# Three SAGE layers, graph attention and feed-forward block over an edge list

A Trainium2 kernel in raw Bass, and a series of changes to it. Each change is traced through the code, then its result is given.

The kernel normalises the node features, runs three SAGE layers, then one attention layer with 8 heads and a feed-forward block. Edges are handled in blocks of 512 and nodes in tiles of 128: `gpsimd` gathers rows by index into a ring of 7 slots, `vector` builds one-hot matrices, and `tensor` sums rows per node in PSUM by multiplying with them. The softmax finds its per-node maximum with segmented scans in both directions over views of one SBUF buffer, `arena`, whose bytes are reused from phase to phase. All five queues are written by hand, and semaphores with counts that run on across the five edge walks order them. `TOTAL` and `since` turn a position inside a walk into such a count.

## The inputs

The reference program's inputs, by name, type and shape:

~~~text
x: float32 [6250, 256]
src: int32 [100000]
dst: int32 [100000]
L0_gnn_W0_self: float32 [256, 256]
L0_gnn_W0_neigh: float32 [256, 256]
L0_gnn_b0: float32 [256]
L0_gnn_W1_self: float32 [256, 256]
L0_gnn_W1_neigh: float32 [256, 256]
L0_gnn_b1: float32 [256]
L0_gnn_W2_self: float32 [256, 256]
L0_gnn_W2_neigh: float32 [256, 256]
L0_gnn_b2: float32 [256]
L1_gnn_Wq: float32 [256, 256]
L1_gnn_bq: float32 [256]
L1_gnn_Wk: float32 [256, 256]
L1_gnn_bk: float32 [256]
L1_gnn_Wv: float32 [256, 256]
L1_gnn_bv: float32 [256]
L1_gnn_Wo: float32 [256, 256]
L1_gnn_bo: float32 [256]
L1_gnn_W1: float32 [256, 512]
L1_gnn_b1: float32 [512]
L1_gnn_W2: float32 [512, 256]
L1_gnn_b2: float32 [256]
L1_gnn_bn1_g: float32 [256]
L1_gnn_bn1_b: float32 [256]
L1_gnn_bn2_g: float32 [256]
L1_gnn_bn2_b: float32 [256]
~~~

## The kernel

This version passes the check below. Parts that the changes do not touch are left out, as marked.

~~~python
from contextlib import ExitStack
import concourse.bass as bass
from concourse import mybir
P = 128
ALU = mybir.AluOpType
ACT = mybir.ActivationFunctionType
AX = mybir.AxisListType
F32 = mybir.dt.float32
BF16 = mybir.dt.bfloat16
I32 = mybir.dt.int32
BIG = 1.0e30
EPS = 1e-5
SLOPE = 0.2
HEADS = 8
BJ = 4
BE = P * BJ
SLOTS = 7
AHEAD = 4
CHUNKS = 14
def gnn_kernel(nc, x, src, dst, sage_w, sage_b, Wq, bq, Wk, bk, Wv, bv, Wo, bo, W1, b1, W2, b2,
               bn1_g, bn1_b, bn2_g, bn2_b, out):
    N, D = x.shape
    E = src.shape[0]
    DF = W1.shape[1]
    C = D // HEADS
    KD, KF = D // P, DF // P
    NT = -(-N // P)
    NP = NT * P
    NL = N - (NT - 1) * P
    NB = -(-E // BE)
    EP = NB * BE
    VS = D + HEADS
    AUX = 2 * HEADS + 1
    CB = NB // CHUNKS
    CE = CB * BE
    CP = CHUNKS * HEADS
    COLS = NB * BJ
    BT = 4
    BN = BT * P
    BATCHES = NT // BT
    GO = 7
    ROUNDS = NB // SLOTS
    assert NB % SLOTS == 0 and NB % CHUNKS == 0 and KD == 2 and CP <= P
    assert NT % GO == 0 and BATCHES % 2 == 0 and NT - BATCHES * BT == 1
    def dram(name, shape, dt=F32):
        return nc.dram_tensor(name, shape, dt, kind="Internal").ap()
# ... lines 47 to 53 left out
    with ExitStack() as ctx:
        def sb(name, shape, dt=F32):
            return ctx.enter_context(nc.sbuf_tensor(name, shape, dt))
        def ps(name, shape):
            return ctx.enter_context(nc.psum_tensor(name, shape, F32))
        def sem(name):
            return ctx.enter_context(nc.semaphore(name))
        hN_words, ring_words = NT * D, SLOTS * BJ * VS
        T = CE + 2
# ... lines 63 to 74 left out
        alpha_t = arena[0:CP, 0:CE]
        fwd_t = arena[0:CP, T:T + CE]
        bwd_t = arena[0:CP, 2 * T:2 * T + CE]
        dst_t = arena[0:CP, 3 * T:4 * T].bitcast(I32)
        keep_t = arena[0:CP, 4 * T:4 * T + T // 2].bitcast(BF16)
        alpha_k = arena[:, T:T + COLS * HEADS].rearrange("p (k q) -> p k q", q=CP)
        max_e = arena[:, 2 * T:2 * T + COLS * HEADS].rearrange("p (k h) -> p k h", h=HEADS)
        o_se = 4 * T + T // 2
        s_src = arena[:, o_se:o_se + COLS * HEADS].rearrange("p (k h) -> p k h", h=HEADS)
        s_dst = arena[:, o_se + COLS * HEADS:o_se + 2 * COLS * HEADS].rearrange("p (k h) -> p k h", h=HEADS)
        aux_e = arena[:, 0:COLS * AUX].rearrange("p (k a) -> p k a", a=AUX)
        assert COLS * AUX <= 2 * T and x_rows_o + 7 * D <= o_se and ring_words <= 2 * COLS * HEADS
        h_cols = arena[:, o_late:o_late + hN_words].rearrange("p (t f n) -> p t f n", f=KD, n=P)
# ... lines 88 to 111 left out
        src_e = sb("src_e", [P, COLS + SLOTS * BJ], I32)
        dst_i = sb("dst_i", [P, COLS], I32)
        dst_e = sb("dst_e", [P, COLS])
        idx = sb("idx", [P, 2, SLOTS * BJ], I32)
        onehot = sb("onehot", [P, BJ, P])
        s_node = sb("s_node", [P, NT, HEADS])
        tile_block = sb("tile_block", [1, NT + 1], I32)
        need = sb("need", [1, NB + SLOTS], I32)
        NI = NB + SLOTS
        blocks_c = arena[:, o_se:o_se + NI]
        cmp_c = arena[:, o_se + NI:o_se + 2 * NI]
        starts_c, count_c, ones_c = (arena[:, o_se + 2 * NI + i:o_se + 2 * NI + i + 1] for i in range(3))
        need_f = arena[0:1, o_se + 3 * NI:o_se + 4 * NI]
        pads = arena[0:1, o_se + 4 * NI:o_se + 4 * NI + 3 * BE].bitcast(I32).rearrange("a (i e) -> a i e", e=BE)
        tiles3 = sb("tiles3", [P, 3 * D])
        mean, h_self, x_tile = (tiles3[:, i * D:(i + 1) * D] for i in range(3))
        lhs = sb("lhs", [P, 2 * KD, P])
        qk = sb("qk", [P, 2 * D])
        vs_tile = sb("vs_tile", [P, VS])
        small = sb("small", [P, 64])
# ... lines 132 to 146 left out
        def col(name, k):
            return cols[:, col_of[name][0] + k:col_of[name][0] + k + 1]
# ... lines 149 to 157 left out
        block = ctx.enter_context(nc.Block())
        def wait(eng, semaphore, value):
            if not isinstance(value, int) or value > 0:
                eng.wait_ge(semaphore, value)
        def first_and_rest(eng, n, body):
            body(0)
            with eng.Fori(1, n) as t:
                body(t)
        def pipeline(eng, n, depth, step):
            for t in range(depth):
                step(t)
            with eng.Fori(depth, n) as t:
                step(t)
            for t in range(n, n + depth):
                step(t)
        def there(t):
            return not isinstance(t, int) or 0 <= t < NT
        def apart(eng):
            eng.sem_inc(passed, 1)
        setup_dmas = []
# ... lines 178 to 187 left out
        CONSTS = 16 * len(setup_dmas)
        def setup_sync(sp):
            sp.dma_start(dst_ext[0:1, 1:1 + E].rearrange("a (r c) -> (a r) c", r=32),
                         dst.rearrange("(r c) -> r c", r=32)).then_inc(ext_in, 16)
            sp.dma_start(src_ext[0:1, 0:E].rearrange("a (r c) -> (a r) c", r=32),
                         src.rearrange("(r c) -> r c", r=32)).then_inc(ext_in, 16)
            norm_x_sync(sp)
            sp.wait_ge(pads_made, 3)
            sp.dma_start(dst_ext[0:1, 0:1], pads[:, 1, 0:1]).then_inc(ext_in, 16)
            sp.dma_start(dst_ext[0:1, 1 + EP:2 + EP], pads[:, 1, 0:1]).then_inc(ext_in, 16)
            sp.dma_start(dst_ext[0:1, 1 + E:1 + EP], pads[:, 0, 0:EP - E]).then_inc(ext_in, 16)
            sp.dma_start(src_ext[0:1, E:EP], pads[:, 2, 0:EP - E]).then_inc(ext_in, 16)
            sp.wait_ge(ext_in, 16 * 6)
            sp.dma_start(dst_i[:].rearrange("p (b j) -> p b j", j=BJ),
                         dst_ext[0:1, 1:1 + EP].rearrange("a (b p j) -> (a p) b j", p=P, j=BJ)).then_inc(edges_in, 16)
            sp.dma_start(src_e[:, 0:COLS].rearrange("p (b j) -> p b j", j=BJ),
                         src_ext[0:1, :].rearrange("a (b p j) -> (a p) b j", p=P, j=BJ)).then_inc(edges_in, 16)
            for to, of in setup_dmas:
                sp.dma_start(to, of).then_inc(const_in, 16)
        def setup_gpsimd(pool):
            pool.memset(pads[:, 0, :], NP).then_inc(pads_made, 1)
            pool.memset(pads[:, 1, :], -1).then_inc(pads_made, 1)
            pool.memset(pads[:, 2, :], 0).then_inc(pads_made, 1)
            pool.iota(iota_n[:], [[1, P]], 0, 0, allow_small_or_imprecise_dtypes=True).then_inc(consts_made, 1)
            pool.iota(part[:], [[0, 1]], 0, 1, allow_small_or_imprecise_dtypes=True).then_inc(consts_made, 1)
            pool.iota(tile_base[:], [[P, NT]], 0, 0, allow_small_or_imprecise_dtypes=True).then_inc(consts_made, 1)
            pool.iota(node_id[:], [[P, NT]], 0, 1, allow_small_or_imprecise_dtypes=True).then_inc(consts_made, 1)
            pool.memset(zero_l[:], 0.0).then_inc(consts_made, 1)
            pool.memset(zero_r[:], 0.0).then_inc(consts_made, 1)
            pool.memset(src_e[:, COLS:], 0).then_inc(consts_made, 1)
            pool.memset(ones_row[:], 1.0).then_inc(consts_made, 1)
            pool.memset(ring[:, :, D:D + 1], 1.0).then_inc(consts_made, 1)
            pool.memset(ones_c, 1.0).then_inc(consts_made, 1)
            pool.iota(starts_c, [[0, 1]], 0, P, allow_small_or_imprecise_dtypes=True).then_inc(consts_made, 1)
            pool.iota(blocks_c, [[1, NI]], -SLOTS, 0, allow_small_or_imprecise_dtypes=True).then_inc(consts_made, 1)
        NCONST = 12
        def setup_vector(dve):
            dve.wait_ge(consts_made, NCONST)
            dve.tensor_scalar(ident[:], iota_n[:], part[:, 0:1], None, ALU.is_equal).then_inc(ident_made, 1)
        def walk_tables_vector(dve):
            TC = NT + 1
            dve.wait_ge(edges_in, 32)
            step = [0]
            def link(ins):
                step[0] += 1
                ins.then_inc(walk_made, 1)
                dve.wait_ge(walk_made, step[0])
            link(dve.tensor_copy(dst_e[:], dst_i[:]))
            dve.wait_ge(walk_turned, 1)
            link(dve.tensor_scalar(cmp_c[0:TC, 0:NB], banks[0:TC, 7, 0:NB], starts_c[0:TC], None, ALU.is_lt))
            link(dve.tensor_reduce(count_c[0:TC], cmp_c[0:TC, 0:NB], AX.X, ALU.add))
            link(dve.tensor_scalar(count_c[0:TC], count_c[0:TC], -1.0, 0.0, ALU.add, ALU.max))
            link(dve.tensor_scalar(cmp_c[0:NT], blocks_c[0:NT], count_c[0:NT], None, ALU.is_ge))
            dve.wait_ge(walk_turned, 2)
            link(dve.tensor_copy(tile_block[:], banks[0:1, 6, 0:TC]))
            dve.wait_ge(walk_turned, 3)
            link(dve.tensor_tensor(need_f, banks[0:1, 5, 0:NI], blocks_c[0:1], ALU.add))
            link(dve.tensor_scalar(need_f, need_f, float(BJ), float(BJ), ALU.mult, ALU.add))
            assert step[0] == WALKED - 1
            dve.tensor_scalar(need[:], need_f, float(BJ), None, ALU.max).then_inc(walk_made, 1)
        WALKED = 9
        def walk_tables_tensor(pe):
            TC = NT + 1
            pe.wait_ge(consts_made, NCONST)
            pe.wait_ge(ident_made, 1)
            pe.wait_ge(walk_made, 1)
            pe.matmul(banks[0:TC, 7, 0:NB], ones_row[0:1, 0:TC], dst_e[0:1, 0:COLS:BJ], start=True, stop=True).then_inc(walk_turned, 1)
            pe.wait_ge(walk_made, 4)
            pe.matmul(banks[0:1, 6, 0:TC], count_c[0:TC], ident[0:TC, 0:TC], start=True, stop=True).then_inc(walk_turned, 1)
            pe.wait_ge(walk_made, 5)
            pe.matmul(banks[0:1, 5, 0:NI], ones_c[0:NT], cmp_c[0:NT], start=True, stop=True).then_inc(walk_turned, 1)
        ln_groups = [(t, min(t + 12, NT - 1)) for t in range(0, NT - 1, 12)]
        ln_groups[-1] = (ln_groups[-1][0], NT)
# ... lines 261 to 269 left out
        x_tiles = x[0:(NT - 1) * P, :].rearrange("(t p) d -> p t d", p=P)
        def norm_x_sync(sp):
            for g, (t0, t1) in enumerate(ln_groups):
                t1 = min(t1, NT - 1)
                sp.dma_start(h_nodes[:, t0:t1, :], x_tiles[:, t0:t1, :]).then_inc(ln_in[g], 16)
            sp.wait_ge(pad_zero, 1)
            sp.dma_start(h_nodes[0:NL, NT - 1, :], x[(NT - 1) * P:N, :]).then_inc(ln_in[-1], 16)
        def norm_x_vector(dve):
            dve.memset(h_nodes[:, NT - 1, :], 0.0).then_inc(pad_zero, 1)
            def fold(g):
# ... lines 280 to 283 left out
                dve.scalar_tensor_tensor(shift[:, t0:t1], bn2[:, t0:t1, 0], -1.0, rstd[:, t0:t1],
                                         ALU.mult, ALU.mult).then_inc(ln_fold, 1)
            for g, (t0, t1) in enumerate(ln_groups):
                dve.wait_ge(ln_in[g], 32 if t1 == NT else 16)
                for t in range(t0, t1):
                    dve.bn_stats(bn6[:, 0, t, :], h_nodes[:, t, :]).then_inc(ln_stats, 1)
# ... lines 290 to 292 left out
                dve.wait_ge(ln_aggr, t1)
                dve.tensor_scalar(rstd[:, t0:t1], bn2[:, t0:t1, 1], EPS, None, ALU.add).then_inc(ln_var, 1)
                if g:
                    fold(g - 1)
            fold(len(ln_groups) - 1)
        def norm_x_scalar(act):
            rows = tables[0].rearrange("(t p) d -> p t d", p=P)
            for g in range(len(ln_groups) + 1):
                if g < len(ln_groups):
                    t0, t1 = ln_groups[g]
                    act.wait_ge(ln_var, g + 1)
                    act.activation(rstd[:, t0:t1], rstd[:, t0:t1], ACT.Sqrt).then_inc(ln_sqrt, 1)
                if g:
                    t0, t1 = ln_groups[g - 1]
                    act.wait_ge(ln_fold, 2 * g)
                    for t in range(t0, t1):
                        act.activation(h_nodes[:, t, :], h_nodes[:, t, :], ACT.Relu, bias=shift[:, t:t + 1],
                                       scale=rstd[:, t:t + 1]).then_inc(ln_done, 1)
                    act.wait_ge(ln_done, t1)
                    act.dma_start(rows[:, t0:t1, :], h_nodes[:, t0:t1, :]).then_inc(stored0, 16)
        PAIRS = NB + NT - 1
        TOTAL = dict(staged=ROUNDS + 1, slots_free=AHEAD + NB, rows_ready=NB, onehot_used=BJ * PAIRS,
                     onehot_made=BJ * PAIRS, base_moved=NT, agg_done=NT, deg=2 * NT, mean_made=NT, self_made=NT,
                     turned=NT, lhs_made=NT, out_done=NT, h_made=NT, stored=16 * NT, landed=16 * BJ * ROUNDS)
        W = {n: sem(n) for n in TOTAL if n != "landed"}
# ... lines 318 to 320 left out
        def since(name, w, v):
            return v + w * TOTAL[name]
        def gathers(pool, w, table, width, may_fill):
            IR = SLOTS * BJ
            def stage_indices(first, half):
                pool.tensor_copy(idx[:, half, :], src_e[:, bass.ds(first, IR)]).then_inc(W["staged"], 1)
            if w:
                pool.wait_ge(W["staged"], since("staged", w, 0))
            stage_indices(0, 0)
            def rounds(i2):
                for half in range(2):
                    i = i2 * 2 + half
                    pool.wait_ge(W["staged"], since("staged", w, i + 1))
                    for s in range(SLOTS):
                        may_fill(i, s)
                        apart(pool)
                        for j in range(BJ):
                            k = s * BJ + j
                            pool.indirect_dma_start(ring[:, k, 0:width], None, table,
                                                    bass.IndirectOffsetOnAxis(idx[:, half, k:k + 1], 0)).then_inc(landed[s], 16)
                    stage_indices((i + 1) * IR, 1 - half)
            first_and_rest(pool, ROUNDS // 2, rounds)
        def pairs_of(eng, i):
            return eng.value_load(need[0:1, bass.ds(i, 1)], min_val=0, max_val=BJ * (NB + NT + 1))
        def relay(sp, w):
            sp.sem_inc(W["slots_free"], AHEAD)
            with sp.Fori(0, ROUNDS) as i:
                for s in range(SLOTS):
                    sp.wait_ge(W["onehot_used"], since("onehot_used", w, pairs_of(sp, i * SLOTS + s + AHEAD)))
                    sp.sem_inc(W["slots_free"], 1)
                    sp.wait_ge(landed[s], since("landed", w, (i + 1) * (16 * BJ)))
                    sp.sem_inc(W["rows_ready"], 1)
        def span(eng, t):
            b0 = eng.value_load(tile_block[0:1, bass.ds(t, 1)], min_val=0, max_val=NB - 1)
            b1 = eng.value_load(tile_block[0:1, bass.ds(t + 1, 1)], min_val=0, max_val=NB - 1)
            return b0, b1
        def base_and_span(dve, w, t):
            b0, b1 = span(dve, t)
            if w > 0 or not isinstance(t, int) or t > 0:
                dve.wait_ge(W["onehot_made"], since("onehot_made", w, (b0 + t) * BJ))
            dve.tensor_scalar(iota_t[:], iota_n[:], tile_base[:, bass.ds(t, 1)], None, ALU.add).then_inc(W["base_moved"], 1)
            return b0, b1
        def onehots(dve, w, t, b0, b1, behind_first=None):
            dve.wait_ge(W["base_moved"], since("base_moved", min(w, 3), t + 1))
            apart(dve)
            def of_block(b):
                for j in range(BJ):
                    dve.wait_ge(W["onehot_used"], since("onehot_used", w, (b + t) * BJ + j + 1))
                    dve.tensor_scalar(onehot[:, j, :], iota_t[:], dst_e[:, bass.ds(b * BJ + j, 1)], None,
                                      ALU.is_equal).then_inc(W["onehot_made"], 1)
            if behind_first is None:
                with dve.Fori(b0, b1 + 1) as b:
                    of_block(b)
            else:
                of_block(b0)
                behind_first()
                with dve.If(b0 < b1):
                    with dve.Fori(b0 + 1, b1 + 1) as b:
                        of_block(b)
        def sage_gpsimd(pool, l):
            pool.wait_ge(*((stored0, 16 * len(ln_groups)) if l == 0 else (W["stored"], l * TOTAL["stored"])))
            pool.wait_ge(consts_made, NCONST)
            pool.wait_ge(edges_in, 32)
            def may_fill(i, s):
                pool.wait_ge(W["slots_free"], since("slots_free", l, i * SLOTS + s + 1))
            gathers(pool, l, tables[l], D, may_fill)
        def sage_sync(sp, l):
            relay(sp, l)
        def sage_tensor(pe, l):
            if l == 0:
                walk_tables_tensor(pe)
                pe.wait_ge(walk_made, WALKED)
                pe.wait_ge(const_in, CONSTS)
                pe.sem_inc(W["onehot_used"], BJ)
            def sums(t):
# ... lines 396 to 414 left out
            def products(t):
                wait(pe, W["h_made"], since("h_made", l, t))
                pe.matmul(dense[:, 0:D], ones_row[:], b_sage[0:1, l, :], start=True, stop=False)
                pe.wait_ge(W["lhs_made"], since("lhs_made", l, t + 1))
# ... lines 419 to 421 left out
            def step(t):
                sums(t)
                turn(t)
                products(t)
# ... lines 426 to 461 left out
            def step(t):
                onehots(dve, l, t, *base_and_span(dve, l, t))
                means(t)
            def last_layer_step(t):
                def between():
                    if there(t - 4):
                        norm_fold_vector(dve, t - 4)
                    if there(t - 3):
                        residual(t - 3)
# ... lines 471 to 483 left out
            def own_rows(t):
                wait(act, W["turned"], since("turned", l, t))
                act.activation(h_self[:], h_nodes[:, t, :], ACT.Copy).then_inc(W["self_made"], 1)
# ... lines 487 to 490 left out
            def store(t):
                act.wait_ge(W["h_made"], since("h_made", l, t + 1))
                act.dma_start(to[t], h_nodes[:, t, :]).then_inc(W["stored"], 16)
            def step(t):
                own_rows(t)
                take_turned(t)
                act.wait_ge(W["out_done"], since("out_done", l, t + 1))
                apart(act)
                act.activation(h_nodes[:, t, :], dense[:, 0:D], ACT.Relu).then_inc(W["h_made"], 1)
                store(t)
# ... lines 501 to 506 left out
            def root_of(t):
                act.wait_ge(Q["var"], t + 1)
                act.activation(root, var_eps, ACT.Sqrt).then_inc(Q["sqrt"], 1)
# ... lines 510 to 530 left out
        Q = {n: sem(f"q_{n}") for n in ("var", "sqrt", "fold", "h_made", "turned", "lhs_made", "out_done",
# ... lines 532 to 566 left out
        def take_normed_scalar(act, t):
            act.wait_ge(Q["turned"], t + 1)
            wait(act, Q["out_done"], t)
            act.activation(lhs_q, tp_q[:, 0:KD, :], ACT.Copy).then_inc(Q["lhs_made"], 1)
        def values_out_scalar(act, t):
            act.wait_ge(Q["taken"], t + 1)
            act.wait_ge(Q["s_made"], t + 1)
            act.dma_start(vs_table.rearrange("(t p) d -> t p d", p=P)[t], vs_tile[:]).then_inc(Q["vs_out"], 16)
# ... lines 575 to 589 left out
        A = {n: sem(f"a_{n}") for n in ("s_taken", "zeroed", "sd_added",
# ... lines 591 to 593 left out
        VS_DONE = 16 * NT
        def gather_values_gpsimd(pool):
            pool.wait_ge(Q["vs_out"], VS_DONE)
            def may_fill(i, s):
                wait(pool, a_stored[s], i * 16)
                pool.wait_ge(A["s_taken"], i * SLOTS + s + 1)
# ... lines 600 to 613 left out
            def link(step, ins):
                ins.then_inc(scan_step, 1)
                dve.wait_ge(scan_step, step)
# ... lines 617 to 623 left out
        def gather_values_sync(sp):
            def one_round(i):
                for s in range(SLOTS):
                    b = i * SLOTS + s
                    sp.wait_ge(W["onehot_used"], since("onehot_used", 3, pairs_of(sp, b)))
                    sp.dma_start(dst_b[:, s, :], dst_ext[0:1, bass.ds(b * BE + 1, BE)].broadcast_to([P, BE])).then_inc(sp_in[s], 16)
                    if s > 0 or not isinstance(i, int):
                        sp.wait_ge(sp_in[s - 1], (i + 1) * 16 if s > 0 else i * 16)
                        sp.sem_inc(A["dst_ready"], 1)
            first_and_rest(sp, ROUNDS, one_round)
            sp.wait_ge(sp_in[SLOTS - 1], ROUNDS * 16)
            sp.sem_inc(A["dst_ready"], 1)
        def gather_values_scalar(act):
            act.sem_inc(A["s_taken"], SLOTS)
            with act.Fori(0, ROUNDS) as i:
                for s in range(SLOTS):
                    act.wait_ge(landed[s], since("landed", 3, (i + 1) * (16 * BJ)))
                    act.activation(s_src[:, bass.ds((i * SLOTS + s) * BJ, BJ), :], ring[:, s * BJ:(s + 1) * BJ, D:VS],
                                   ACT.Copy).then_inc(A["s_taken"], 1)
                    act.dma_start(v_edges[i * SLOTS + s].rearrange("p (j d) -> p j d", d=D),
                                  ring[:, s * BJ:(s + 1) * BJ, 0:D]).then_inc(a_stored[s], 16)
        def gather_values_vector(dve):
            dve.memset(s_dst[:], 0.0).then_inc(A["zeroed"], 1)
            dve.wait_ge(A["zeroed"], 1)
            dve.sem_inc(A["sd_added"], 1)
            with dve.Fori(0, NT) as t:
                b0, b1 = span(dve, t)
                dve.tensor_copy(small[:, 16:17], node_id[:, bass.ds(t, 1)]).then_inc(A["node_made"], 1)
                dve.wait_ge(A["node_made"], t + 1)
                apart(dve)
# ... lines 654 to 658 left out
                def add(b):
                    dve.wait_ge(W["onehot_used"], since("onehot_used", 3, (b + t) * BJ + 2 * BJ))
                    at_b = s_dst[:, bass.ds(b * BJ, BJ), :].rearrange("p k h -> p (k h)")
                    dve.tensor_tensor(at_b, at_b, aux_ps[:, 0:BJ * HEADS], ALU.add).then_inc(A["sd_added"], 1)
                dve.wait_ge(A["dst_ready"], b0 + 1)
                one_hots(b0, range(BJ))
                with dve.If(b0 < b1):
# ... lines 666 to 681 left out
        B = {n: sem(f"b_{n}") for n in ("step", "turned", "taken", "alpha", "scan", "row", "rowps",
                                        "colps", "max_made", "back", "back_taken", "args", "exps", "aux_made")}
        BG = CB
        def turn_bank(g):
            return banks[:, 5 + g % 2, :].rearrange("p (j n) -> p j n", n=P)
        def softmax_tensor(pe):
# ... lines 688 to 695 left out
                pe.wait_ge(B["scan"], d + 1)
                for k in range(3):
                    last = pe.transpose(aux_ps[0:1, k * CP:(k + 1) * CP], ccol[0:CP, k:k + 1], ident[0:CP, 0:CP])
                last.then_inc(B["rowps"], 1)
                pe.wait_ge(B["row"], d + 1)
                pe.matmul(dense2[0:CP, 0:1], crow[0:1, 5, :], ones_row[0:1, 0:1], start=True, stop=True).then_inc(B["colps"], 1)
            pe.wait_ge(B["max_made"], 1)
            for g in range(BG):
                if g >= 2:
                    pe.wait_ge(B["back_taken"], g - 1)
                for j in range(BJ):
                    last = pe.transpose(turn_bank(g)[:, j, 0:CP], fwd_t[:, g * BE + j:(g + 1) * BE:BJ], ident[0:CP, 0:CP])
                last.then_inc(B["back"], 1)
        def softmax_scalar(act):
            for g in range(BG):
                act.wait_ge(B["turned"], g + 1)
                act.activation(alpha_t[:, g * BE:(g + 1) * BE].rearrange("q (p j) -> q p j", j=BJ),
                               turn_bank(g)[0:CP, :, :].rearrange("q j p -> q p j"), ACT.Copy).then_inc(B["taken"], 1)
            for g in range(BG):
                act.wait_ge(B["back"], g + 1)
                to = max_e.rearrange("p (c k) h -> p k c h", c=CHUNKS)[:, g * BJ:(g + 1) * BJ]
                act.activation(to, turn_bank(g)[:, :, 0:CP].rearrange("p j (c h) -> p j c h", h=HEADS), ACT.Copy).then_inc(B["back_taken"], 1)
            act.wait_ge(B["args"], 1)
            act.activation(aux_e[:, :, HEADS:2 * HEADS], s_dst[:], ACT.Exp).then_inc(B["exps"], 1)
            act.wait_ge(B["args"], 2)
            act.activation(aux_e[:, :, 0:HEADS], s_src[:], ACT.Exp).then_inc(B["exps"], 1)
        def softmax_vector(dve):
            steps = [0]
            def link(ins):
                steps[0] += 1
                ins.then_inc(B["step"], 1)
                dve.wait_ge(B["step"], steps[0])
            dve.wait_ge(A["sd_added"], NB + NT)
            early = slice(0, (NB - CB) * BJ)
            dve.wait_ge(A["s_taken"], SLOTS + NB - CB)
            link(dve.tensor_tensor(s_src[:, early], s_src[:, early], s_dst[:, early], ALU.add))
            link(dve.scalar_tensor_tensor(s_src[:, early], s_src[:, early], SLOPE, s_src[:, early], ALU.mult, ALU.max))
            late = slice((NB - CB) * BJ, COLS)
            dve.wait_ge(A["s_taken"], SLOTS + NB)
            for s in range(SLOTS):
                dve.wait_ge(a_stored[s], 16 * ROUNDS)
            link(dve.tensor_tensor(s_src[:, late], s_src[:, late], s_dst[:, late], ALU.add))
            link(dve.scalar_tensor_tensor(s_src[:, late], s_src[:, late], SLOPE, s_src[:, late], ALU.mult, ALU.max))
            dve.tensor_copy(alpha_k.rearrange("p k (c h) -> p c k h", c=CHUNKS),
                            s_src.rearrange("p (c k) h -> p c k h", c=CHUNKS)).then_inc(B["alpha"], 1)
            link(dve.tensor_tensor(s_dst[:], s_dst[:], s_dst[:], ALU.add))
            link(dve.scalar_tensor_tensor(s_dst[:], s_dst[:], SLOPE, s_dst[:], ALU.mult, ALU.max))
            dve.wait_ge(B["taken"], BG)
            for d in range(2):
                if d == 0:
                    run, flip = fwd_t, slice(None)
                    keep, out_edge, in_edge = keep_t[:, 0:CE], slice(CE - 1, CE), keep_t[:, 0:1]
                else:
                    run, flip = bwd_t, slice(None, None, -1)
                    keep, out_edge, in_edge = keep_t[:, 1:CE + 1], slice(0, 1), keep_t[:, CE:CE + 1]
                link(dve.tensor_tensor_scan(run[:, flip], keep[:, flip], alpha_t[:, flip], -BIG, ALU.add, ALU.max))
                link(dve.tensor_copy(ccol[0:CP, 0:1], run[:, out_edge]))
                link(dve.tensor_copy(ccol[0:CP, 2:3], in_edge))
                dve.tensor_tensor(ccol[0:CP, 1:2], in_edge, same, ALU.add).then_inc(B["scan"], 1)
                dve.wait_ge(B["rowps"], d + 1)
                link(dve.tensor_copy(crow[0:1, 0:3, :].rearrange("a k (h c) -> a k h c", h=HEADS),
                                     aux_ps[0:1, 0:3 * CP].rearrange("a (k c h) -> a k h c", k=3, h=HEADS)))
                link(dve.tensor_tensor_scan(crow[0:1, 3, flip], crow[0:1, 1, flip], crow[0:1, 0, flip], -BIG, ALU.add, ALU.max))
                link(dve.memset(crow[0:1, 4, :], -BIG))
                to, of = (slice(1, CP), slice(0, CP - 1)) if d == 0 else (slice(0, CP - 1), slice(1, CP))
                link(dve.tensor_tensor(crow[0:1, 4, to], crow[0:1, 3, of], crow[0:1, 2, to], ALU.add))
                dve.tensor_copy(crow[0:1, 5, :].rearrange("a (c h) -> a h c", h=HEADS),
                                crow[0:1, 4, :].rearrange("a (h c) -> a h c", h=HEADS)).then_inc(B["row"], 1)
                dve.wait_ge(B["colps"], d + 1)
                link(dve.tensor_copy(ccol[0:CP, 4:5], dense2[0:CP, 0:1]))
                tmp = bwd_t if d == 0 else alpha_t
                link(dve.tensor_scalar(tmp, dst_t[:, 1:CE + 1], ends[d], -BIG, ALU.not_equal, ALU.mult))
                link(dve.scalar_tensor_tensor(run, tmp, ccol[0:CP, 4:5], run, ALU.add, ALU.max))
            dve.tensor_tensor(fwd_t, fwd_t, bwd_t, ALU.max).then_inc(B["max_made"], 1)
            dve.wait_ge(B["back_taken"], BG)
            link(dve.tensor_tensor(max_e[:], max_e[:], s_dst[:], ALU.max))
            dve.tensor_tensor(s_dst[:], s_dst[:], max_e[:], ALU.subtract).then_inc(B["args"], 1)
            dve.tensor_tensor(s_src[:], s_src[:], max_e[:], ALU.subtract).then_inc(B["args"], 1)
            link(dve.tensor_tensor(aux_e[:, :, 2 * HEADS], dst_i[:], dst_e[:], ALU.is_lt))
            dve.wait_ge(B["exps"], 1)
            own = aux_e[:, :, HEADS:2 * HEADS]
            dve.tensor_tensor(own, own, aux_e[:, :, 2 * HEADS:AUX].broadcast_to([P, COLS, HEADS]),
                              ALU.mult).then_inc(B["aux_made"], 1)
        C2 = {n: sem(f"c_{n}") for n in ("aux_there", "rows_ready", "agg_done", "agg_taken", "step", "attn_made", "v_in", "hln_in",
                                         "turned", "lhs_made", "out_done", "h_made", "stats")}
        late_in = sem("late_in")
        def weigh_sync(sp):
            sp.wait_ge(B["exps"], 2)
            for to, of in ((w_o, Wo), (w_1, W1), (w_2, W2)):
                sp.dma_start(to, of.rearrange("(k p) n -> p k n", p=P)).then_inc(late_in, 16)
            with sp.Fori(0, ROUNDS) as i:
                for s in range(SLOTS):
                    b = i * SLOTS + s
                    sp.wait_ge(W["onehot_used"], since("onehot_used", 4, pairs_of(sp, b)))
                    sp.dma_start(v_ring[:, s * BJ:(s + 1) * BJ, 0:D],
                                 v_edges[b].rearrange("p (j d) -> p j d", d=D)).then_inc(sp_in[s], 16)
        def weigh_gpsimd(pool):
            pool.wait_ge(B["aux_made"], 1)
            pool.wait_ge(B["exps"], 2)
            with pool.Fori(0, ROUNDS) as i:
                for s in range(SLOTS):
                    pool.wait_ge(sp_in[s], (i + 1) * 16 + 16 * ROUNDS)
                    apart(pool)
                    of_b = bass.ds((i * SLOTS + s) * BJ, BJ)
                    pool.tensor_copy(v_ring[:, s * BJ:(s + 1) * BJ, D:D + AUX], aux_e[:, of_b, :]).then_inc(C2["aux_there"], 1)
                    v = v_ring[:, s * BJ:(s + 1) * BJ, 0:D].rearrange("p j (h c) -> p j h c", h=HEADS)
                    w = aux_e[:, of_b, 0:HEADS].rearrange("p j (h o) -> p j h o", o=1)
                    pool.tensor_tensor(v, v, w.broadcast_to([P, BJ, HEADS, C]), ALU.mult).then_inc(C2["rows_ready"], 1)
        def weigh_tensor(pe):
            pe.wait_ge(late_in, 48)
            AW = D + AUX
            def step(t):
                if there(t):
                    b0, b1 = span(pe, t)
                    wait(pe, C2["agg_taken"], t)
                    pe.matmul(agg[:, 0:AW], zero_l[:], zero_r[:, 0:AW], start=True, stop=False)
                    with pe.Fori(b0, b1 + 1) as b:
                        pe.wait_ge(C2["aux_there"], b + 1)
                        apart(pe)
                        pe.wait_ge(C2["rows_ready"], b + 1)
                        for j in range(BJ):
                            pe.wait_ge(W["onehot_made"], since("onehot_made", 4, (b + t) * BJ + j + 1))
                            pe.matmul(agg[:, 0:AW], onehot[:, j, :], v_ring[:, (b % SLOTS) * BJ + j, :],
                                      start=False, stop=False).then_inc(W["onehot_used"], 1)
                    pe.matmul(agg[:, 0:AW], zero_l[:], zero_r[:, 0:AW], start=False, stop=True).then_inc(C2["agg_done"], 1)
                if there(t - 1):
                    pe.wait_ge(C2["attn_made"], t)
                    wait(pe, C2["lhs_made"], t - 1)
                    for k in range(KD):
                        last = pe.transpose(tp[:, k, :], mean[:, k * P:(k + 1) * P], ident[:])
                    last.then_inc(C2["turned"], 1)
                if there(t - 2):
                    pe.wait_ge(C2["lhs_made"], t - 1)
                    wait(pe, C2["h_made"], KD * (t - 2))
                    pe.wait_ge(C2["hln_in"], 16 * (t - 1))
                    for f in range(KD):
                        fs = slice(f * P, (f + 1) * P)
                        for k in range(KD):
                            pe.matmul(dense[:, fs], w_o[:, k, fs], lhs[:, k, :], start=k == 0, stop=False)
                        last = pe.matmul(dense[:, fs], h_self[:, fs], ident[:], start=False, stop=True)
                    last.then_inc(C2["out_done"], 1)
            pipeline(pe, NT, 2, step)
        def weigh_vector(dve):
            own, den = small[:, 8:16], small[:, 16:24]
            step = C2["step"]
            STEPS = 5
            def heads(a):
                return a.rearrange("p (h c) -> p h c", h=HEADS)
            def spread(a):
                return a.rearrange("p (h o) -> p h o", o=1).broadcast_to([P, HEADS, C])
            def attention(t):
                dve.wait_ge(C2["agg_taken"], t + 1)
                dve.tensor_scalar(own, sums[:, D + HEADS:D + 2 * HEADS], sums[:, D + 2 * HEADS:D + AUX], 1.0,
                                  ALU.subtract, ALU.add).then_inc(step, 1)
                dve.wait_ge(step, t * STEPS + 1)
                dve.tensor_tensor(den, sums[:, D:D + HEADS], own, ALU.add).then_inc(step, 1)
                dve.wait_ge(C2["v_in"], 16 * t + 16)
                dve.tensor_tensor(heads(x_tile[:]), heads(x_tile[:]), spread(own), ALU.mult).then_inc(step, 1)
                dve.wait_ge(step, t * STEPS + 2)
                dve.reciprocal(den, den).then_inc(step, 1)
                dve.wait_ge(step, t * STEPS + 4)
                dve.tensor_tensor(x_tile[:], x_tile[:], sums[:, 0:D], ALU.add).then_inc(step, 1)
                dve.wait_ge(step, t * STEPS + 5)
                wait(dve, C2["turned"], t)
                dve.tensor_tensor(heads(mean[:]), heads(x_tile[:]), spread(den), ALU.mult).then_inc(C2["attn_made"], 1)
            def tile_step(t):
                def between():
                    if there(t - 1):
                        attention(t - 1)
                    if there(t - 4):
                        dve.wait_ge(C2["h_made"], KD * (t - 3))
                        apart(dve)
                        tile_stats(dve, t - 4, C2["stats"])
                if there(t):
                    onehots(dve, 4, t, *base_and_span(dve, 4, t), behind_first=between)
                else:
                    between()
            pipeline(dve, NT, 4, tile_step)
        def tile_stats(dve, t, done):
            nodes = NL if isinstance(t, int) and t == NT - 1 else P
            for f in range(KD):
                dve.bn_stats(bn6[:, f, t, :], h_cols[:, t, f, 0:nodes]).then_inc(done, 1)
        def weigh_scalar(act):
            def step(t):
                if there(t):
                    wait(act, C2["attn_made"], t)
                    act.dma_start(x_tile[:], vs_table.rearrange("(t p) d -> t p d", p=P)[t, :, 0:D]).then_inc(C2["v_in"], 16)
                    act.wait_ge(C2["agg_done"], t + 1)
                    act.activation(sums, agg[:, 0:D + AUX], ACT.Copy).then_inc(C2["agg_taken"], 1)
                if there(t - 1):
                    wait(act, C2["out_done"], t - 1)
                    act.dma_start(h_self[:], hln_dram[t - 1]).then_inc(C2["hln_in"], 16)
                    act.wait_ge(C2["turned"], t)
                    act.activation(lhs[:, 0:KD, :], tp[:, 0:KD, :], ACT.Copy).then_inc(C2["lhs_made"], 1)
                if there(t - 2):
                    act.wait_ge(C2["out_done"], t - 1)
                    apart(act)
                    for f in range(KD):
                        act.activation(h_cols[:, t - 2, f, :], dense[:, f * P:(f + 1) * P], ACT.Identity,
                                       bias=col("bo", f)).then_inc(C2["h_made"], 1)
            pipeline(act, NT, 2, step)
        F = {n: sem(f"f_{n}") for n in ("step", "var", "root", "hb_made", "f1_done", "f1_taken", "z_done", "z_made",
                                        "stats2", "x1_in", "zs_made", "turned", "o_made", "o_out")}
        scale, bias, var = (lambda f, i=i: small[:, 32 + 8 * f + i:33 + 8 * f + i] for i in (3, 4, 2))
        FOLD_STEPS = 5 * KD
        def fold_norm(dve, w, gname, bname):
            n = w * FOLD_STEPS
            for f in range(KD):
# ... lines 904 to 906 left out
                dve.wait_ge(F["step"], n)
                dve.tensor_scalar(var(f), mv[:, 1:2], EPS, None, ALU.add).then_inc(F["var"], 1)
            dve.wait_ge(F["root"], KD * (w + 1))
            for ins in (lambda f: dve.reciprocal(var(f), var(f)),
# ... lines 911 to 925 left out
        def nodes_of(i):
            return (NT - BATCHES * BT) * P if isinstance(i, int) and i == BATCHES else BN
        def tiles_of(a, i):
            return a[:, 0:nodes_of(i)].rearrange("p (t n) -> p t n", n=P)
        def feed_forward_vector(dve):
            dve.wait_ge(C2["stats"], KD * NT)
            fold_norm(dve, 0, "g1", "b1n")
            def norm(i):
                for f in range(KD):
                    dve.tensor_scalar(batch(i, f), batch(i, f), scale(f), bias(f), ALU.mult, ALU.add).then_inc(F["hb_made"], 1)
            with dve.Fori(0, BATCHES) as i:
                norm(i)
# ... lines 938 to 960 left out
        def turned_bank(g):
            return banks[:, g % 2 * 4:g % 2 * 4 + 4, :].rearrange("p k n -> p (k n)")
# ... lines 963 to 1002 left out
        def feed_forward_scalar(act):
            roots(act, 0)
            def take(i, half):
                for m in range(KF):
# ... lines 1007 to 1009 left out
                    act.activation(f1[:, half, m, 0:nodes_of(i)], banks[:, m, 0:nodes_of(i)], ACT.Relu,
                                   bias=col("b1", m)).then_inc(F["f1_taken"], 1)
            def two(i2):
                for half in range(2):
                    take(i2 * 2 + half, half)
# ... lines 1015 to 1018 left out
            for g in range(NT // GO):
                for f in range(KD):
                    of = h_cols[:, g * GO:(g + 1) * GO, f, :]
                    act.activation(of, of, ACT.Identity, bias=bias(f), scale=scale(f)).then_inc(F["zs_made"], 1)
        def feed_forward_sync(sp):
            sp.wait_ge(C2["rows_ready"], NB)
            sp.wait_ge(C2["aux_there"], NB)
            for g in range(NT // GO):
                gs = slice(g * GO, (g + 1) * GO)
# ... lines 1028 to 1036 left out
        def _(sp):
            setup_sync(sp)
            sp.wait_ge(walk_made, WALKED)
            for l in range(3):
                sage_sync(sp, l)
            scan_marks_sync(sp)
            gather_values_sync(sp)
            weigh_sync(sp)
            feed_forward_sync(sp)
        @block.scalar
        def _(act):
            norm_x_scalar(act)
            for l in range(3):
                sage_scalar(act, l)
            gather_values_scalar(act)
            softmax_scalar(act)
            weigh_scalar(act)
            feed_forward_scalar(act)
        @block.vector
        def _(dve):
            setup_vector(dve)
            norm_x_vector(dve)
            walk_tables_vector(dve)
            for l in range(3):
                sage_vector(dve, l)
            scan_marks_vector(dve)
            gather_values_vector(dve)
            softmax_vector(dve)
            weigh_vector(dve)
            feed_forward_vector(dve)
        @block.tensor
        def _(pe):
            for l in range(3):
                sage_tensor(pe, l)
            gather_values_tensor(pe)
            softmax_tensor(pe)
            weigh_tensor(pe)
            feed_forward_tensor(pe)
        @block.gpsimd
        def _(pool):
            setup_gpsimd(pool)
            for l in range(3):
                sage_gpsimd(pool, l)
            gather_values_gpsimd(pool)
            weigh_gpsimd(pool)
_INS = ["x", "src", "dst"] + [f"L0_gnn_{n}" for i in range(3) for n in (f"W{i}_self", f"W{i}_neigh", f"b{i}")] + [
    f"L1_gnn_{n}" for n in ("Wq", "bq", "Wk", "bk", "Wv", "bv", "Wo", "bo", "W1", "b1", "W2", "b2",
                            "bn1_g", "bn1_b", "bn2_g", "bn2_b")]
def kernel(**inputs):
# ... lines 1086 to 1091 left out
    for name in _INS:
        v = _np.ascontiguousarray(inputs[name])
        arrays[f"in_{name}_dram"] = v
        a[name] = nc.dram_tensor(f"in_{name}_dram", v.shape, _mybir.dt.from_np(v.dtype), kind="ExternalInput").ap()
    out = nc.dram_tensor("out_0_dram", inputs["x"].shape, _mybir.dt.float32, kind="ExternalOutput").ap()
# ... lines 1097 to 1103 left out
~~~

## The check

Each version is built for the chip and then run in the instruction-level simulator with its race detector on. The run must end, and the outputs must be finite and agree with the reference within bounds. A version can fail by a data race (a PSUM bank conflict among them), a semaphore race, a deadlock, NaN or inf, wrong values, a read of memory that it has not written, or a refusal by the build. The simulator fills memory that was never written with NaN and refuses most reads of bytes that still belong to an earlier tile.

## Change 1, to the kernel above

~~~diff
--- before.py
+++ after.py
@@ -716,9 +716,9 @@
                 to = max_e.rearrange("p (c k) h -> p k c h", c=CHUNKS)[:, g * BJ:(g + 1) * BJ]
                 act.activation(to, turn_bank(g)[:, :, 0:CP].rearrange("p j (c h) -> p j c h", h=HEADS), ACT.Copy).then_inc(B["back_taken"], 1)
             act.wait_ge(B["args"], 1)
+            act.activation(aux_e[:, :, 0:HEADS], s_src[:], ACT.Exp).then_inc(B["exps"], 1)
+            act.wait_ge(B["args"], 2)
             act.activation(aux_e[:, :, HEADS:2 * HEADS], s_dst[:], ACT.Exp).then_inc(B["exps"], 1)
-            act.wait_ge(B["args"], 2)
-            act.activation(aux_e[:, :, 0:HEADS], s_src[:], ACT.Exp).then_inc(B["exps"], 1)
         def softmax_vector(dve):
             steps = [0]
             def link(ins):
@@ -726,16 +726,11 @@
                 ins.then_inc(B["step"], 1)
                 dve.wait_ge(B["step"], steps[0])
             dve.wait_ge(A["sd_added"], NB + NT)
-            early = slice(0, (NB - CB) * BJ)
-            dve.wait_ge(A["s_taken"], SLOTS + NB - CB)
-            link(dve.tensor_tensor(s_src[:, early], s_src[:, early], s_dst[:, early], ALU.add))
-            link(dve.scalar_tensor_tensor(s_src[:, early], s_src[:, early], SLOPE, s_src[:, early], ALU.mult, ALU.max))
-            late = slice((NB - CB) * BJ, COLS)
             dve.wait_ge(A["s_taken"], SLOTS + NB)
             for s in range(SLOTS):
                 dve.wait_ge(a_stored[s], 16 * ROUNDS)
-            link(dve.tensor_tensor(s_src[:, late], s_src[:, late], s_dst[:, late], ALU.add))
-            link(dve.scalar_tensor_tensor(s_src[:, late], s_src[:, late], SLOPE, s_src[:, late], ALU.mult, ALU.max))
+            link(dve.tensor_tensor(s_src[:], s_src[:], s_dst[:], ALU.add))
+            link(dve.scalar_tensor_tensor(s_src[:], s_src[:], SLOPE, s_src[:], ALU.mult, ALU.max))
             dve.tensor_copy(alpha_k.rearrange("p k (c h) -> p c k h", c=CHUNKS),
                             s_src.rearrange("p (c k) h -> p c k h", c=CHUNKS)).then_inc(B["alpha"], 1)
             link(dve.tensor_tensor(s_dst[:], s_dst[:], s_dst[:], ALU.add))
@@ -769,10 +764,10 @@
             dve.tensor_tensor(fwd_t, fwd_t, bwd_t, ALU.max).then_inc(B["max_made"], 1)
             dve.wait_ge(B["back_taken"], BG)
             link(dve.tensor_tensor(max_e[:], max_e[:], s_dst[:], ALU.max))
+            dve.tensor_tensor(s_src[:], s_src[:], max_e[:], ALU.subtract).then_inc(B["args"], 1)
             dve.tensor_tensor(s_dst[:], s_dst[:], max_e[:], ALU.subtract).then_inc(B["args"], 1)
-            dve.tensor_tensor(s_src[:], s_src[:], max_e[:], ALU.subtract).then_inc(B["args"], 1)
             link(dve.tensor_tensor(aux_e[:, :, 2 * HEADS], dst_i[:], dst_e[:], ALU.is_lt))
-            dve.wait_ge(B["exps"], 1)
+            dve.wait_ge(B["exps"], 2)
             own = aux_e[:, :, HEADS:2 * HEADS]
             dve.tensor_tensor(own, own, aux_e[:, :, 2 * HEADS:AUX].broadcast_to([P, COLS, HEADS]),
                               ALU.mult).then_inc(B["aux_made"], 1)
@@ -791,7 +786,6 @@
                                  v_edges[b].rearrange("p (j d) -> p j d", d=D)).then_inc(sp_in[s], 16)
         def weigh_gpsimd(pool):
             pool.wait_ge(B["aux_made"], 1)
-            pool.wait_ge(B["exps"], 2)
             with pool.Fori(0, ROUNDS) as i:
                 for s in range(SLOTS):
                     pool.wait_ge(sp_in[s], (i + 1) * 16 + 16 * ROUNDS)
@@ -859,18 +853,16 @@
                 wait(dve, C2["turned"], t)
                 dve.tensor_tensor(heads(mean[:]), heads(x_tile[:]), spread(den), ALU.mult).then_inc(C2["attn_made"], 1)
             def tile_step(t):
-                def between():
-                    if there(t - 1):
-                        attention(t - 1)
-                    if there(t - 4):
-                        dve.wait_ge(C2["h_made"], KD * (t - 3))
-                        apart(dve)
-                        tile_stats(dve, t - 4, C2["stats"])
                 if there(t):
-                    onehots(dve, 4, t, *base_and_span(dve, 4, t), behind_first=between)
-                else:
-                    between()
-            pipeline(dve, NT, 4, tile_step)
+                    b0, b1 = base_and_span(dve, 4, t)
+                    onehots(dve, 4, t, b0, b1, (lambda: attention(t - 1)) if there(t - 1) else (lambda: None))
+                elif there(t - 1):
+                    attention(t - 1)
+                if there(t - 3):
+                    dve.wait_ge(C2["h_made"], KD * (t - 2))
+                    apart(dve)
+                    tile_stats(dve, t - 3, C2["stats"])
+            pipeline(dve, NT, 3, tile_step)
         def tile_stats(dve, t, done):
             nodes = NL if isinstance(t, int) and t == NT - 1 else P
             for f in range(KD):
~~~

This change reverses the two subtract/`Exp` pairs, waits for both exponentials before `aux_made`, processes `s_src` whole, and gathers `tile_stats` one tile earlier, after the one-hots. Two things are to be checked: whether each `B["args"]` count in `softmax_scalar` stands for the operand read behind it, and whether the `h_made` count awaited in `tile_step` is reachable without work that `vector` has yet to issue.

In `softmax_vector` the first subtract now writes `s_src` and the second `s_dst`, each adding 1 to `B["args"]`. In `softmax_scalar` the wait for 1 precedes the `Exp` of `s_src`, the wait for 2 that of `s_dst`. The Trainium skill ("PSUM — Partial Sum Buffer") states that VectorE and ScalarE queues are strict FIFO and that an engine's increment fires on completion, so each count names a finished operand. Likewise `exps` at 2 covers both column groups, and `aux_made`, behind that wait, carries both to `weigh_gpsimd`. The whole-`s_src` add waits for `SLOTS + NB`, the seed of 7 plus all NB copies.

With `KD` = 2, `tile_step(t)` awaits `h_made` at 2 * (t - 2), tiles 0 to t - 3. `weigh_tensor` and `weigh_scalar` finish tile t - 3 in their step t - 1. That step needs the one-hots of tile t - 1 and `attn_made` at t - 1, so `attention(t - 2)`. `vector` issued both in `tile_step(t - 1)`, so no later vector work is in the chain. Depth 3 still runs `tile_stats` for all NT tiles.

Verdict: it passes the check.

Result: the version passed the check.

## Change 2, to the kernel above

~~~diff
--- before.py
+++ after.py
@@ -781,14 +781,16 @@
         late_in = sem("late_in")
         def weigh_sync(sp):
             sp.wait_ge(B["exps"], 2)
-            for to, of in ((w_o, Wo), (w_1, W1), (w_2, W2)):
-                sp.dma_start(to, of.rearrange("(k p) n -> p k n", p=P)).then_inc(late_in, 16)
-            with sp.Fori(0, ROUNDS) as i:
+            def one_round(i):
                 for s in range(SLOTS):
                     b = i * SLOTS + s
                     sp.wait_ge(W["onehot_used"], since("onehot_used", 4, pairs_of(sp, b)))
                     sp.dma_start(v_ring[:, s * BJ:(s + 1) * BJ, 0:D],
                                  v_edges[b].rearrange("p (j d) -> p j d", d=D)).then_inc(sp_in[s], 16)
+                if isinstance(i, int):
+                    for to, of in ((w_o, Wo), (w_1, W1), (w_2, W2)):
+                        sp.dma_start(to, of.rearrange("(k p) n -> p k n", p=P)).then_inc(late_in, 16)
+            first_and_rest(sp, ROUNDS, one_round)
         def weigh_gpsimd(pool):
             pool.wait_ge(B["aux_made"], 1)
             pool.wait_ge(B["exps"], 2)
~~~

This change peels round 0 of `weigh_sync` and issues the loads of `w_o`, `w_1` and `w_2` after that round's `v_ring` loads instead of before them. Two things are to be checked: whether every `onehot_used` count awaited in round 0 is reachable while `weigh_tensor` still waits for `late_in`, and whether the three loads are issued exactly once, so that `late_in` reaches 48.

`blocks_c` starts at `-SLOTS`, so for b = 0 to 6 it holds -7 to -1. No tile starts at a negative block, and `need` becomes max((0 + v) * 4 + 4, 4) = 4. Round 0 therefore awaits `onehot_used` at 4 * TOTAL + 4. In `gather_values_vector`, `add` awaits 3 * TOTAL + (PAIRS - 1) * 4 + 8 for the last pair, which is the same number. `softmax_vector` starts behind `sd_added` at `NB + NT`, the seed of 1 plus all PAIRS adds, and `weigh_sync` starts behind `exps` at 2, which that work leads to. Every count of round 0 has been reached before the round begins, without one matmul of `weigh_tensor`.

`first_and_rest` calls `body(0)` with a Python integer and then traces the body inside `eng.Fori(1, n)`, where `i` is not an integer. The three loads are thus issued once, 3 * 16 = 48, and ahead of round 1, whose waits do need `weigh_tensor`. Each `sp_in[s]` still receives one load per round, `ROUNDS` in all, so the counts in `weigh_gpsimd` stand.

Verdict: it passes the check.

Result: the version passed the check.

## Change 3, on top of change 1

~~~diff
--- before.py
+++ after.py
@@ -764,10 +764,10 @@
             dve.tensor_tensor(fwd_t, fwd_t, bwd_t, ALU.max).then_inc(B["max_made"], 1)
             dve.wait_ge(B["back_taken"], BG)
             link(dve.tensor_tensor(max_e[:], max_e[:], s_dst[:], ALU.max))
+            dve.tensor_tensor(s_dst[:], s_dst[:], max_e[:], ALU.subtract).then_inc(B["args"], 1)
             dve.tensor_tensor(s_src[:], s_src[:], max_e[:], ALU.subtract).then_inc(B["args"], 1)
-            dve.tensor_tensor(s_dst[:], s_dst[:], max_e[:], ALU.subtract).then_inc(B["args"], 1)
             link(dve.tensor_tensor(aux_e[:, :, 2 * HEADS], dst_i[:], dst_e[:], ALU.is_lt))
-            dve.wait_ge(B["exps"], 2)
+            dve.wait_ge(B["exps"], 1)
             own = aux_e[:, :, HEADS:2 * HEADS]
             dve.tensor_tensor(own, own, aux_e[:, :, 2 * HEADS:AUX].broadcast_to([P, COLS, HEADS]),
                               ALU.mult).then_inc(B["aux_made"], 1)
~~~

This change makes `softmax_vector` subtract `max_e` from `s_dst` before `s_src`, and lowers its wait before the `own` multiply to `exps` 1. Two things are to be checked: whether `args` at 1 means that the operand of the first `Exp` in `softmax_scalar` is complete, and whether `exps` at 1 means that `aux_e[:, :, HEADS:2 * HEADS]` has been written.

In the version it starts from, the first `Exp` of `softmax_scalar` reads `s_src[:]` behind `act.wait_ge(B["args"], 1)`. The subtract that adds the first `args` now writes `s_dst`, and the one that writes `s_src` adds the second. The Trainium skill ("PSUM — Partial Sum Buffer") gives VectorE a strict FIFO queue with increments on completion. At `args` = 1, then, only the `s_dst` subtract is known to be finished. ScalarE is released to read `s_src` while VectorE rewrites the same columns in place. `args` at 2 is awaited only before the second `Exp`, and no other semaphore lies between the two instructions. The read of `s_src` races with that write.

The `exps` place is broken as well. The first `Exp` fills `aux_e` columns 0 to 7, so `exps` at 1 says nothing about columns 8 to 15, which the second `Exp` writes and the `own` multiply reads and rewrites. That fault is met second, because `exps` cannot reach 1 until the first `Exp` has made its unordered read.

Verdict: it fails with a data race.

Result: the version failed with a data race.

~~~text
RaceCondition: Single-core race (core 0)
READ(arena) without proper synchronization with prior op WRITE(arena) which is DVE instruction #5534, but this READ is only synchronized with DVE instructions through #5533.
Prior Instruction I-3728 : DVE TensorTensor out=[dt.float32@arena_set+32265:[[44809, 128], [1, 6272]]] in=[dt.float32@arena_set+32265:[[44809, 128], [1, 6272]], dt.float32@arena_set+14340:[[44809, 128], [1, 6272]]] op=AluOpType.subtract  update:S[b_args]++1
Current Instruction I-1680 : ACT Activation wait:S[b_args]>=1 out=[dt.float32@arena_set:[[44809, 128], [17, 784], [1, 8]]] in=[dt.float32@arena_set+32265:[[44809, 128], [1, 6272]], 0, 1, 0] func=ActivationFunctionType.Exp  update:S[b_exps]++1
~~~

## Change 4, on top of change 2

~~~diff
--- before.py
+++ after.py
@@ -78,7 +78,7 @@
         dst_t = arena[0:CP, 3 * T:4 * T].bitcast(I32)
         keep_t = arena[0:CP, 4 * T:4 * T + T // 2].bitcast(BF16)
         alpha_k = arena[:, T:T + COLS * HEADS].rearrange("p (k q) -> p k q", q=CP)
-        max_e = arena[:, 2 * T:2 * T + COLS * HEADS].rearrange("p (k h) -> p k h", h=HEADS)
+        max_e = arena[:, 3 * T:3 * T + COLS * HEADS].rearrange("p (k h) -> p k h", h=HEADS)
         o_se = 4 * T + T // 2
         s_src = arena[:, o_se:o_se + COLS * HEADS].rearrange("p (k h) -> p k h", h=HEADS)
         s_dst = arena[:, o_se + COLS * HEADS:o_se + 2 * COLS * HEADS].rearrange("p (k h) -> p k h", h=HEADS)
@@ -699,8 +699,8 @@
                 last.then_inc(B["rowps"], 1)
                 pe.wait_ge(B["row"], d + 1)
                 pe.matmul(dense2[0:CP, 0:1], crow[0:1, 5, :], ones_row[0:1, 0:1], start=True, stop=True).then_inc(B["colps"], 1)
-            pe.wait_ge(B["max_made"], 1)
             for g in range(BG):
+                pe.wait_ge(B["max_made"], g + 1)
                 if g >= 2:
                     pe.wait_ge(B["back_taken"], g - 1)
                 for j in range(BJ):
@@ -725,11 +725,15 @@
                 steps[0] += 1
                 ins.then_inc(B["step"], 1)
                 dve.wait_ge(B["step"], steps[0])
+            def loops(part):
+                link(dve.tensor_tensor(s_dst[:, part], s_dst[:, part], s_dst[:, part], ALU.add))
+                link(dve.scalar_tensor_tensor(s_dst[:, part], s_dst[:, part], SLOPE, s_dst[:, part], ALU.mult, ALU.max))
             dve.wait_ge(A["sd_added"], NB + NT)
             early = slice(0, (NB - CB) * BJ)
             dve.wait_ge(A["s_taken"], SLOTS + NB - CB)
             link(dve.tensor_tensor(s_src[:, early], s_src[:, early], s_dst[:, early], ALU.add))
             link(dve.scalar_tensor_tensor(s_src[:, early], s_src[:, early], SLOPE, s_src[:, early], ALU.mult, ALU.max))
+            loops(early)
             late = slice((NB - CB) * BJ, COLS)
             dve.wait_ge(A["s_taken"], SLOTS + NB)
             for s in range(SLOTS):
@@ -738,8 +742,7 @@
             link(dve.scalar_tensor_tensor(s_src[:, late], s_src[:, late], SLOPE, s_src[:, late], ALU.mult, ALU.max))
             dve.tensor_copy(alpha_k.rearrange("p k (c h) -> p c k h", c=CHUNKS),
                             s_src.rearrange("p (c k) h -> p c k h", c=CHUNKS)).then_inc(B["alpha"], 1)
-            link(dve.tensor_tensor(s_dst[:], s_dst[:], s_dst[:], ALU.add))
-            link(dve.scalar_tensor_tensor(s_dst[:], s_dst[:], SLOPE, s_dst[:], ALU.mult, ALU.max))
+            loops(late)
             dve.wait_ge(B["taken"], BG)
             for d in range(2):
                 if d == 0:
@@ -766,7 +769,9 @@
                 tmp = bwd_t if d == 0 else alpha_t
                 link(dve.tensor_scalar(tmp, dst_t[:, 1:CE + 1], ends[d], -BIG, ALU.not_equal, ALU.mult))
                 link(dve.scalar_tensor_tensor(run, tmp, ccol[0:CP, 4:5], run, ALU.add, ALU.max))
-            dve.tensor_tensor(fwd_t, fwd_t, bwd_t, ALU.max).then_inc(B["max_made"], 1)
+            for g in range(BG):
+                of = slice(g * BE, (g + 1) * BE)
+                dve.tensor_tensor(fwd_t[:, of], fwd_t[:, of], bwd_t[:, of], ALU.max).then_inc(B["max_made"], 1)
             dve.wait_ge(B["back_taken"], BG)
             link(dve.tensor_tensor(max_e[:], max_e[:], s_dst[:], ALU.max))
             dve.tensor_tensor(s_dst[:], s_dst[:], max_e[:], ALU.subtract).then_inc(B["args"], 1)
@@ -804,7 +809,6 @@
                     w = aux_e[:, of_b, 0:HEADS].rearrange("p j (h o) -> p j h o", o=1)
                     pool.tensor_tensor(v, v, w.broadcast_to([P, BJ, HEADS, C]), ALU.mult).then_inc(C2["rows_ready"], 1)
         def weigh_tensor(pe):
-            pe.wait_ge(late_in, 48)
             AW = D + AUX
             def step(t):
                 if there(t):
@@ -826,6 +830,8 @@
                     for k in range(KD):
                         last = pe.transpose(tp[:, k, :], mean[:, k * P:(k + 1) * P], ident[:])
                     last.then_inc(C2["turned"], 1)
+                if isinstance(t, int) and t == 1:
+                    pe.wait_ge(late_in, 48)
                 if there(t - 2):
                     pe.wait_ge(C2["lhs_made"], t - 1)
                     wait(pe, C2["h_made"], KD * (t - 2))
~~~

This change moves `max_e` to `3 * T`, splits the final `fwd_t` maximum and its `max_made` waits by group, splits the `s_dst` self-loop work, and delays the `late_in` wait. Two things are to be checked: whether the bytes under the new `max_e` have had their last read before `softmax_scalar` fills it, and whether `late_in` at 48 still precedes the first read of `w_o`.

`COLS * HEADS` is 14 * CB * 4 * 8 = 448 * CB words, less than `CE` = 512 * CB. The words of the new `max_e` therefore lie inside those of `dst_t` and end short of `keep_t`. The last read of `dst_t` is the `tensor_scalar` into `tmp` with d = 1, a `link`, so VectorE waits for its end before issuing any final maximum. `tensor` transposes group g behind `max_made` at g + 1, the very columns that group wrote, and ScalarE fills `max_e` behind `back`. `bwd_t`, which later maxima still read, sits at `2 * T`, apart from it. `loops` doubles each `s_dst` column once, after the `s_src` add that reads it.

`w_o` is first read under `there(t - 2)`, which is false in steps 0 and 1. The wait for 48 closes the second part of step 1, where `t` is a Python integer, so it precedes step 2 on the same queue. Of the matmuls and transposes that `weigh_tensor` issues before it, all but tile 0's zeroing matmul into `agg` stay behind `exps` at 2, because they stand behind a wait for `aux_there`. `weigh_sync` issues the loads right after round 0, whose seven `need` entries equal `BJ` and ask for nothing from `weigh_tensor`; the wait therefore ends.

Verdict: it passes the check.

Result: the version passed the check.

## Change 5, to the kernel above

~~~diff
--- before.py
+++ after.py
@@ -766,7 +766,9 @@
                 tmp = bwd_t if d == 0 else alpha_t
                 link(dve.tensor_scalar(tmp, dst_t[:, 1:CE + 1], ends[d], -BIG, ALU.not_equal, ALU.mult))
                 link(dve.scalar_tensor_tensor(run, tmp, ccol[0:CP, 4:5], run, ALU.add, ALU.max))
-            dve.tensor_tensor(fwd_t, fwd_t, bwd_t, ALU.max).then_inc(B["max_made"], 1)
+            for g in range(BG):
+                of = slice(g * BE, (g + 1) * BE)
+                dve.tensor_tensor(fwd_t[:, of], fwd_t[:, of], bwd_t[:, of], ALU.max).then_inc(B["max_made"], 1)
             dve.wait_ge(B["back_taken"], BG)
             link(dve.tensor_tensor(max_e[:], max_e[:], s_dst[:], ALU.max))
             dve.tensor_tensor(s_dst[:], s_dst[:], max_e[:], ALU.subtract).then_inc(B["args"], 1)
~~~

This change splits the final maximum of `fwd_t` and `bwd_t` into `BG` column groups, each incrementing `max_made` by one. Two things are to be checked: whether the wait for `max_made` in `softmax_tensor` covers every `fwd_t` column its transposes read, and whether `softmax_scalar` writes `max_e`, which shares the bytes of `bwd_t` from `2 * T`, only after the last read of `bwd_t`.

The maximum over `CE` = BG * 512 columns is now BG instructions, and group g adds the (g + 1)th `max_made`. `softmax_tensor` has `pe.wait_ge(B["max_made"], 1)` once, ahead of its loop, so it is released when columns 0 to 511 are done. The transposes for g = 0 read only those. For g = 1 the wait under `if g >= 2` is skipped, and the transposes into `turn_bank(1)` read `fwd_t` columns 512 to 1023, which the second maximum may still be writing. No semaphore orders that read behind the write.

The `max_e` place fails too. `back` at 1 lets `softmax_scalar` write group 0 of `max_e`, 14 pieces at c * 32 * CB words from `2 * T`. They reach word 416 * CB of the 512 * CB in `bwd_t`, where later maxima have yet to read. That fault comes second: the write needs the last transpose of group 0 to complete and its semaphore to arrive, while the transposes of group 1 stand directly behind it with no wait.

Verdict: it fails with a data race.

Result: the version failed with a data race.

~~~text
RaceCondition: Single-core race (core 0)
READ(arena) without proper synchronization with prior op WRITE(arena) which is DVE instruction #5534, but this READ is only synchronized with DVE instructions through #5533.
Prior Instruction I-3729 : DVE TensorTensor out=[dt.float32@arena_set+7682:[[44809, 112], [1, 512]]] in=[dt.float32@arena_set+7682:[[44809, 112], [1, 512]], dt.float32@arena_set+14852:[[44809, 112], [1, 512]]] op=AluOpType.max  update:S[b_max_made]++1
Current Instruction I-6035 :  PE Matmult out=[dt.float32@banks_set+3072:[[4096, 128], [1, 112]]] in=[dt.float32@ident_set:[[128, 112], [1, 112]], dt.float32@arena_set+7682:[[44809, 112], [4, 128]]] start_tensor_calc=True stop_tensor_calc=True is_transpose=True tile_size=(128, 128) tile_position=(0, 0) 
~~~
